# A change to a kernel

A Trainium2 kernel in raw Bass. Each change is traced through the code before it is run; then its result is given, and at the end why.

## The inputs

The reference program's inputs, by name, type and shape:

~~~text
x: float32 [8, 256, 512]
ctx_2048: float32 [8, 256, 512]
mask_BxS2_ff1: float32 [8, 256]
L0_xattn_Wq: float32 [512, 512]
L0_xattn_bq: float32 [512]
L0_xattn_Wk: float32 [512, 512]
L0_xattn_bk: float32 [512]
L0_xattn_Wv: float32 [512, 512]
L0_xattn_bv: float32 [512]
L0_xattn_Wqf: float32 [64, 32]
L0_xattn_Wkf: float32 [64, 32]
L0_xattn_Wo: float32 [512, 512]
L0_xattn_bo: float32 [512]
L0_ffn_w_gate: float32 [2048, 512]
L0_ffn_w_up: float32 [2048, 512]
L0_ffn_w_down: float32 [512, 2048]
L0_ffn_subln_weight: float32 [2048]
~~~

## The kernel

This version passes the check below. Parts that the changes do not touch are left out, as marked.

~~~python
from contextlib import ExitStack
from itertools import groupby
import numpy as np
import concourse.bass as bass
from concourse import mybir
from concourse.alu_op_type import AluOpType as ALU
ACT = mybir.ActivationFunctionType
F32 = mybir.dt.float32
F32R = mybir.dt.float32r
BF16 = mybir.dt.bfloat16
AX_X = mybir.AxisListType.X
P = 128
NB = 8
T = 256
H = 512
KC = H // P
NP = 8
FI = 2048
HF = FI // 2
VW = 66
VP = 68
NT = NB * T // P
WARM = 13
TERNARY_AFTER = ((2, "kv"), (3, "values"), (5, "values"))
Y_ON_DVE = tuple(range(32))
YK_ON_DVE = (30,)
YB_ON_ACT = (27, 28, 29, 31)
HIGH_BANKS = (27, 29, 31)
HALVED = (14, 15)
TAIL = "D9 G12.0:a Q0123 K MG12.0:b,G12.1,D10 S0 S1 G13.0 G13.1 G14.0 G14.1 G15.0 G15.1 B012345 D11 D12 D13 D14 D15"
MAGIC = 12582912.0
COST = {
    "pe": {"kT#.#.#.#": 0.1135, "v#.#.#.#": 0.2285, "kf#.#.#": 0.118, "kv#.#.#.#": 0.06, "qT#.#.#.#": 0.117, "qf#.#.#.#": 0.118,
           "pr#.#.#": 0.229, "at#.#.#": 0.0475, "G#.#": 0.2157, "G#.#.#.#": 0.2157, "U#.#": 0.2157, "U#.#.#.#": 0.2157, "D#.#": 0.2157,
           "oT#.#": 0.109, "xT#.#": 0.109},
    "act": {
        "R#": 0.91, "RR#": 0.96, "Wk.hi#": 0.54, "Wo.hi#": 0.96, "Wq.hi#": 0.96, "Wv.hi#": 0.54, "ctx#.hi#": 0.95, "feat.hi": 0.43,
        "fpad.hi": 0.33, "kT#.#.hi": 0.36, "kv#.#": 0.2, "kvh#.even": 0.33, "kvh#.odd": 0.34, "oT#.hi": 0.49,
        "qT#.#.copy": 0.36, "qT#.#.hi": 0.36, "qf#.#.hi": 0.48, "w#.#.abs": 1.91, "w#.#.fma": 1.99, "xT#.hi": 0.48, "xq#.m": 0.71,
        "yk#": 1.15, "zz#": 1.05,
    },
    "dve": {
        "Wk.lo#": 0.61, "Wo.lo#": 1.16, "Wq.lo#": 1.14, "Wv.lo#": 0.67, "Y#": 1.13, "Z#": 1.14, "am#": 0.6, "ctx#.lo#": 1.13,
        "dn#.#": 0.08, "feat.lo": 0.36, "fpad.lo": 0.34, "kT#.#.lo": 0.39, "kf#.#.rows": 0.67, "kvl#.even": 0.34, "kvl#.odd": 0.34,
        "ln#.#.agg": 0.09, "ln#.#.bst": 0.6, "oT#.lo": 0.6, "on#.#": 0.34, "qT#.#.lo": 0.39, "qf#.#.lo": 0.6, "rd#.#": 0.11, "sx#": 0.12,
        "sy#": 0.08, "v#.#.rows": 0.61, "w#.#.min": 1.14, "w#.#.tern": 0.6, "w#.mean": 0.06, "w#.scale": 0.14, "w#.sum": 0.07, "x#.#": 0.6,
        "xT#.lo": 0.6, "xm#": 0.46, "xn#": 0.46, "xq#.b": 0.33, "y#": 0.66, "y#.#": 0.39, "yb#": 0.6, "yk#": 0.72, "ym#": 1.13,
        "zeros": 0.24,
    },
    "pool": {
        "CW": 0.25, "Y#": 2.33, "c#": 0.22, "cc#": 0.1, "cm#": 0.03, "crs#": 0.18, "kk#": 0.1, "kvh#": 1.5, "kvl#": 1.52,
        "ln#.#.rstd": 0.53, "ln#.#.var": 0.1, "mx#": 0.29, "ones": 0.09, "rs#": 0.47, "so#": 0.16, "ss#": 0.11, "sx#": 0.25, "sxi#": 0.2,
        "syi#": 0.22, "ve#": 0.17, "xbo#": 1.44,
    },
}
LAND = {"xqT#": 2.5, "yqT#": 4.3, "yqT#.#": 3.2}
SLACK = 0.1
URGENT = {}
HOLDS = ("Y", "xbo", "kvh", "kvl")
HELD = ("kk", "kvl", "xn", "xm", "yb", "yk")
def kind(name):
    return "".join("#" if d else "".join(g) for d, g in groupby(name, str.isdigit))
class Plan:
    def __init__(self):
        self.steps = []
        self.index = {}
    def add(self, lane, name, cost, waits, fn, dma=None):
        waits = [w for w in waits if w]
        assert name not in self.index, name
        self.index[name] = len(self.steps)
        self.steps.append((lane, name, cost, waits, fn, dma))
        return name
# ... lines 73 to 78 left out
        for i, (lane, _, _, waits, _, _) in enumerate(self.steps):
# ... lines 80 to 95 left out
        before = list(missing)
# ... lines 97 to 157 left out
        at = {}
# ... lines 159 to 195 left out
        def sync(e):
            run("sp", e)
            e.wait_ge(dma_sems["out"], issued["out"])
        block.sync(sync)
def xattn_bitffn_kernel(nc, x_d, ctx_d, wk_d, wv_d, wq_d, wo_d, feat_d, small_d, bv_d, bo_d, g_d, wg_d, wu_d, wd_d, out_d):
    pl = Plan()
    add = pl.add
    dma_names = ["xqT0", "xqT1", "xqT2", "yqT0", "yqT1", "yqT2", "yqT3"] + [f"yqH{i}.{hh}" for i in HALVED for hh in range(2)]
    with ExitStack() as es:
        def sb(name, shape, dt):
            return es.enter_context(nc.sbuf_tensor(name, shape, dt))
        ps = es.enter_context(nc.psum_tensor("ps", [P, 8, 512], F32))
        small = sb("small", [P, 152], F32)
        eye, bq, bk, mask = small[:, 0:128], small[:, 128:132], small[:, 132:136], small[:, 136:152]
        kvc = sb("kvc", [P, NB, NP, 33], F32)
        cm = sb("cm", [P, 4], F32)
        wsum = sb("wsum", [P, 12], F32)
        wst = sb("wst", [P, 16], F32)
        st = sb("st", [P, 2, NT, 6], F32)
        mv = sb("mv", [P, 2, NT, 2], F32)
        lnv = sb("lnv", [P, 2, NT], F32)
        rstd = sb("rstd", [P, 2, NT], F32)
        tk = sb("tk", [P, 18, NT], F32)
        dn = sb("dn", [P, 2, 16], F32)
        rd = sb("rd", [P, 2, 16], F32)
        AM, SXI, SX, SX3, CC, C2, S0, S1, SS, VE, RS, CRS, M0, M1, MX, SYI, SO, KK = range(18)
        sy = sb("sy", [P, NT], F32)
        es.enter_context(nc.sbuf_tensor("pad352", [P, 88], F32, side="right"))
        fth = es.enter_context(nc.sbuf_tensor("fth", [P, 384], F32R, side="right"))
        ftl = es.enter_context(nc.sbuf_tensor("ftl", [P, 512], F32R, side="right"))
        with ExitStack() as queries:
            wqh = queries.enter_context(nc.sbuf_tensor("wqh", [P, KC, H], F32R, side="right"))
            wql = queries.enter_context(nc.sbuf_tensor("wql", [P, KC, H], F32R, side="right"))
        yqTq = es.enter_context(nc.sbuf_tensor("yqTq", [P, 16, P], BF16, side="right"))
        es.enter_context(nc.sbuf_tensor("kept", [P, 3072], F32, side="right"))
        woh = sb("woh", [P, KC, H], F32R)
        wol = sb("wol", [P, KC, H], F32R)
        qoh = sb("qoh", [P, 1024], F32R)
        qol = sb("qol", [P, 1024], F32R)
        tern = [sb(n, [P, 4 * FI], BF16) for n in ("tg", "tu", "td")]
        g_b = sb("g_b", [P, FI], F32)
        bo_b = sb("bo_b", [P, H], F32)
        xs = sb("xs", [P, NT, H], F32)
        xn = sb("xn", [P, 2, H], F32)
        top = es.enter_context(ExitStack())
        aph = top.enter_context(nc.sbuf_tensor("aph", [P, 2048], F32R))
        apl = top.enter_context(nc.sbuf_tensor("apl", [P, 2048], F32R))
        with ExitStack() as early:
            def sbk(name, shape, dt):
                return early.enter_context(nc.sbuf_tensor(name, shape, dt))
# ... lines 246 to 248 left out
            wkl = sbk("wkl", [P, KC, H], F32R)
            kp = sbk("kp", [P, 2, 1024], F32)
            vt = sbk("vt", [P, 4, NP, VP], F32)
            fpd = sbk("fpd", [P, 256], F32R)
            bv_b = bo_b
            fraw = kp[:, 0, 0:640]
        def sbt(name, shape, dt):
            return top.enter_context(nc.sbuf_tensor(name, shape, dt))
        kvh = sbt("kvh", [P, NP, VW], F32R)
        kvl = sbt("kvl", [P, NP, VW], F32R)
        qy = sbt("qy", [P, 1024], F32R)
        rb = sbt("rb", [P, HF], F32)
        zb = sbt("zb", [P, 3, HF], F32)
# ... lines 262 to 270 left out
        LATE = NT - 3
# ... lines 272 to 274 left out
        def zbuf(u):
            z = zuser[u]
            before = [w for w in range(u) if zuser[w] == z]
            return zbe[:, :] if z == 3 else zb[:, z, :], before[-1] if before else None
        def yqT(i):
            return yqTq[:, :, :] if i == NT - 1 else yqTe[:, i - LATE, :, :] if i in (LATE, LATE + 1) else yqT2[:, i % 2, :, :]
        def f32(ap):
            return ap.bitcast(F32)
        def dma(name, mb, waits, out, in_, sem):
            if sem not in dma_names:
                dma_names.append(sem)
            return add("sp", name, 2.9 * mb, waits, lambda e: e.dma_start(out, in_), sem)
        def mm(name, cost, waits, out, lhsT, rhs, start, stop):
            return add("pe", name, cost, waits, lambda e: e.matmul(out, lhsT, rhs, start=start, stop=stop))
        def act(name, cost, waits, out, in_, func, **kw):
            return add("act", name, cost, waits, lambda e: e.activation(out, in_, func, **kw))
        def tt(lane, name, cost, waits, out, a, b, op):
            return add(lane, name, cost, waits, lambda e: e.tensor_tensor(out, a, b, op))
        def ts(lane, name, cost, waits, out, a, s1, s2, op0, op1):
            return add(lane, name, cost, waits, lambda e: e.tensor_scalar(out, a, s1, s2, op0, op1))
        def stt(name, cost, waits, out, a, s, b, op0, op1):
            return add("dve", name, cost, waits, lambda e: e.scalar_tensor_tensor(out, a, s, b, op0, op1))
        def recip(name, cost, waits, out, a):
            return add("dve", name, cost, waits, lambda e: e.reciprocal(out, a))
        def products(tag, cost, waits, out, left, right, first=True, last=True):
            (lh, ll), (rh, rl) = left, right
            mm(tag + ".0", cost, waits, out, lh, rh, first, False)
            mm(tag + ".1", cost, [], out, lh, rl, False, False)
            return mm(tag + ".2", cost, [], out, ll, rh, False, last)
# ... lines 304 to 308 left out
        slot_user = [[], [], [], []]
        def load_slot(name, s, src):
            return dma(name, 1.0, slot_user[s], slot[s], src, f"slot{s}")
        def split(tag, s, n, hi, lo, loads, war=()):
            w = FI // n
            slot_user[s] = []
            for h in range(n):
                c = slice(w * h, w * h + w)
                waits = [loads[h % len(loads)], *war]
                hh = act(f"{tag}.hi{h}", 0.06 + w * 8.7e-4, waits, hi[:, c], slot[s][:, c], ACT.Copy)
                slot_user[s].append(tt("dve", f"{tag}.lo{h}", 0.07 + w * 1.04e-3, [hh] + waits, lo[:, c], slot[s][:, c], f32(hi[:, c]), ALU.subtract))
            return slot_user[s]
        def flat(t):
            return t[:, :, :].rearrange("p a b -> p (a b)")
        bank_user = {b: [] for b in range(8)}
        listed = []
        turn = [0]
        end1 = "at1.7.2"
        def ctx_load(b, n=1):
            w = KC * T // n
            for h in range(n):
                c = slice(w * h, w * h + w)
                dma(f"ctx{b}.in{h}", 0.5 / n, ctx_lo[b - 2] if b > 1 else [], craw[:, b % 2, c], ctx_d[b][:, c], f"ctx{b % 2}.{h}")
        def ctx_split(b, n=1):
            war = [f"v{b - 2}.1.3.2"] if b > 1 else []
            w = KC * T // n
            ctx_lo[b] = []
            for h in range(n):
                o = slice(w * h, w * h + w)
                c = slice(1024 * (b % 2) + w * h, 1024 * (b % 2) + w * h + w)
                act(f"ctx{b}.hi{h}", 0.06 + w * 8.7e-4, [f"ctx{b}.in{h}"] + war, aph[:, c], craw[:, b % 2, o], ACT.Copy)
                ctx_lo[b].append(tt("dve", f"ctx{b}.lo{h}", 0.07 + w * 1.04e-3, [f"ctx{b}.in{h}", f"ctx{b}.hi{h}"] + war, apl[:, c], craw[:, b % 2, o], f32(aph[:, c]), ALU.subtract))
        ctx_lo = {}
        cw = [slice(H * c, H * c + H) for c in range(KC)]
        def load_piece(c):
            dma(f"Wk.in{c}", 0.25, [], slot[0][:, cw[c]], wk_d[:, cw[c]], f"Wk{c}")
        def load_values(c):
            dma(f"Wv.in{c}", 0.25, [], slot[1][:, cw[c]], wv_d[:, cw[c]], f"Wv{c}")
        ctx_load(0, 4)
        for c in range(KC):
            load_piece(c)
        dma("small", 0.1, [], small[:, :], small_d, "small")
        dma("feat", 0.25, [], fraw, feat_d, "feat")
        for c in range(KC):
            load_values(c)
        dma("bv", 0.25, [], bv_b[:, :], bv_d, "bv")
        ctx_load(1)
        load_slot("Wq", 2, wq_d)
        ctx_split(0, 4)
        Wk_lo = split("Wk", 0, KC, flat(wkh), flat(wkl), [f"Wk.in{c}" for c in range(KC)])
        act("feat.hi", 0.52, ["feat"], fth[:, :], fraw[:, 0:384], ACT.Copy)
        act("fpad.hi", 0.4, ["feat"], fpd[:, :], fraw[:, 384:640], ACT.Copy)
        tt("dve", "fpad.lo", 0.4, ["fpad.hi"], ftl[:, 256:512], fraw[:, 384:640], f32(fpd[:, :]), ALU.subtract)
        tt("dve", "feat.lo", 0.4, ["feat.hi"], ftl[:, 0:256], fraw[:, 0:256], f32(fth[:, 0:256]), ALU.subtract)
        Wv_lo = split("Wv", 1, KC, flat(woh), flat(wol), [f"Wv.in{c}" for c in range(KC)])
        Wq_lo = split("Wq", 2, 2, flat(wqh), flat(wql), ["Wq"])
        dma("g", 1.0, [], g_b[:, :], g_d, "g")
        raw_d = [wg_d, wu_d, wd_d]
        chunk_slot = [3, 0, 1, 2]
        def ternary_load(w):
            for c in range(4):
                s = chunk_slot[c]
                ld = load_slot(f"w{w}.{c}", s, raw_d[w][:, c * 2048:c * 2048 + 2048])
                act(f"w{w}.{c}.abs", 1.85, [ld], tern[w][:, c * 2048:c * 2048 + 2048], slot[s], ACT.Abs, accum_out=wsum[:, 4 * w + c:4 * w + c + 1])
        def ternary(w):
            q = 4 * w
            add("dve", f"w{w}.sum", 0.07, [f"w{w}.{c}.abs" for c in range(4)],
                lambda e: e.tensor_reduce(wst[:, q:q + 1], wsum[:, q:q + 4], AX_X, ALU.add))
            total = ps[:, 6, 511:512]
            mm(f"w{w}.all", 0.25, [f"w{w}.sum", "ones"] + bank_user[6], total, wst[:, q:q + 1].broadcast_to((P, P)), vt[:, 0, 0, 32:33], True, True)
            bank_user[6] = [ts("dve", f"w{w}.mean", 0.1, [f"w{w}.all"], wst[:, q + 2:q + 3], total, 1.0 / (FI * H), 1e-5, ALU.mult, ALU.max)]
            recip(f"w{w}.scale", 0.07, [f"w{w}.mean"], wst[:, q + 3:q + 4], wst[:, q + 2:q + 3])
            for c in range(4):
                s = chunk_slot[c]
                t = tern[w][:, c * 2048:c * 2048 + 2048]
                act(f"w{w}.{c}.fma", 1.95, [f"w{w}.scale", f"w{w}.{c}.abs", "cm0"], slot[s], slot[s], ACT.Identity, scale=wst[:, q + 3:q + 4], bias=cm[:, 0:1])
                ts("dve", f"w{w}.{c}.min", 1.13, [f"w{w}.{c}.fma"], t, slot[s], MAGIC, 1.0, ALU.subtract, ALU.min)
                slot_user[s] = [f"w{w}.{c}.min"]
                add("dve", f"w{w}.{c}.tern", 0.6, [f"w{w}.{c}.min"], lambda e, t=t: e.tensor_scalar(t, t, -1.0, None, ALU.max))
        def means(b, stage):
            if (b, stage) in TERNARY_AFTER:
                w = TERNARY_AFTER.index((b, stage))
                ternary(w)
                if w < 2:
                    ternary_load(w + 1)
        Mg, Mu, Md = wst[:, 2:3], wst[:, 6:7], wst[:, 10:11]
        CW = wst[:, 12:13]
        def biased(tag, oqs, outs, k, bias, copy=None):
            for oq, src in zip(oqs, outs):
                act(f"{tag}.{oq}.hi", 0.4, [k, "small"], qoh[:, T * oq:T * oq + T], src, ACT.Identity, bias=bias[:, oq:oq + 1])
                if copy is not None:
                    act(f"{tag}.{oq}.copy", 0.4, [k, "small"], copy[:, T * oq:T * oq + T], src, ACT.Identity, bias=bias[:, oq:oq + 1])
            los = []
            copies = [f"{tag}.{oq}.copy" for oq in oqs] if copy is not None else []
            for oq, src in zip(oqs, outs):
                qs = slice(T * oq, T * oq + T)
                los.append(stt(f"{tag}.{oq}.lo", 0.4, [f"{tag}.{oqs[-1]}.hi", f"{tag}.{oq}.hi", k, "small"] + copies, qol[:, qs], src, bias[:, oq:oq + 1], f32(qoh[:, qs]), ALU.add, ALU.subtract))
            return los
        def keys(b):
            c0 = 1024 * (b % 2)
            first = b == 0
            banks = (0, 1, 2, 3) if first else (2, 2, 3, 3) if b % 2 else (0, 0, 1, 1)
            order = [(oq, kc) for kc in range(1, KC) for oq in range(4)] if first else [(oq, kc) for oq in range(4) for kc in range(KC)]
            outs = [ps[:, banks[oq], 256 * (0 if first else oq % 2):256 * (0 if first else oq % 2) + 256] for oq in range(4)]
            if first:
                for z, waits in enumerate((["ctx0.hi0", "Wk.hi0"], [ctx_lo[0][0]], [Wk_lo[0]])):
                    for oq in range(4):
                        ws = slice(P * oq, P * oq + P)
                        left, right = (wkl if z == 2 else wkh)[:, 0, ws], (apl if z == 1 else aph)[:, c0:c0 + T]
                        mm(f"kT0.{oq}.0.{z}", 0.12, waits if oq == 0 else [], outs[oq], left, right, z == 0, False)
            for oq, kc in order:
                waits = [ctx_lo[b][kc * len(ctx_lo[b]) // KC], Wk_lo[kc]]
                if kc == 0 and oq % 2 == 0:
                    waits += bank_user[banks[oq]]
                ws = slice(P * oq, P * oq + P)
                cs = slice(c0 + T * kc, c0 + T * kc + T)
                k = products(f"kT{b}.{oq}.{kc}", 0.12, waits, outs[oq], (wkh[:, kc, ws], wkl[:, kc, ws]), (aph[:, cs], apl[:, cs]), kc == 0, kc == KC - 1)
                if kc == KC - 1 and (first or oq % 2):
                    oqs = (oq,) if first else (oq - 1, oq)
                    bank_user[banks[oq]] = biased(f"kT{b}", oqs, [outs[z] for z in oqs], k, bk)
        def values(b, t):
            c0 = 1024 * (b % 2)
            out = ps[:, 4 + t, :]
            calls = []
            for kc in range(KC):
                cs = slice(c0 + T * kc + P * t, c0 + T * kc + P * t + P)
                for z in range(3):
                    def call(kc=kc, cs=cs, z=z):
                        waits = [Wv_lo[kc]] + ctx_lo[b] + (bank_user[4 + t] if kc == z == 0 else [])
                        left, right = apl if z == 2 else aph, wol if z == 1 else woh
                        last = kc == KC - 1 and z == 2
                        k = mm(f"v{b}.{t}.{kc}.{z}", 0.23, waits, out, left[:, cs], right[:, kc, :], kc == z == 0, last)
                        if last:
                            dst = vt[:, (2 * b + t) % 4, :, :].rearrange("p a (c d) -> p a c d", c=2)[:, :, :, 0:32]
                            src = out.rearrange("p (a c d) -> p a c d", a=NP, c=2)
                            bvv = bv_b[:, :].rearrange("p (a c d) -> p a c d", a=NP, c=2)
                            bank_user[4 + t] = [tt("dve", f"v{b}.{t}.rows", 0.62, [k, "bv", "ones"], dst, src, bvv, ALU.add)]
                    calls.append(call)
            return calls
        def features(b):
            for t in range(2):
                for hf in range(2):
                    bank = (2 - 2 * t if b % 2 == 0 else 2 * t) + hf
                    for q in (2 * hf, 2 * hf + 1):
                        out = ps[:, bank, 256 * (q % 2):256 * (q % 2) + 256]
                        i = 2 * b + t
                        waits = [f"kT{b}.{q}.lo", "feat.lo"] + (bank_user[bank] if q % 2 == 0 else [])
                        qs = slice(T * q + P * t, T * q + P * t + P)
                        k = products(f"kf{i}.{q}", 0.118, waits, out, (qoh[:, qs], qol[:, qs]), (fth[:, 0:256], ftl[:, 0:256]))
                    bank_user[bank] = [ts("dve", f"kf{i}.{hf}.rows", 0.66, [k, "small", "fpad.lo"], kp[:, t, 512 * hf:512 * hf + 512], ps[:, bank, :], 0.0, mask[:, i:i + 1], ALU.max, ALU.mult)]
        def kv(b):
            calls = []
            for half in range(2):
                for pr in range(4 * half, 4 * half + 4):
                    for t in range(2):
                        for hd in range(2):
                            def call(half=half, pr=pr, t=t, hd=hd):
                                i = 2 * b + t
                                waits = [f"kf{i}.{half}.rows", f"v{b}.{t}.rows"] + (bank_user[6 + half] if pr % 4 == t == hd == 0 else [])
                                rows = slice(64 * hd, 64 * hd + 64)
                                out = ps[rows, 6 + half, 33 * (pr % 4):33 * (pr % 4) + 33]
                                left, right = kp[:, t, P * pr + 64 * hd:P * pr + 64 * hd + 64], vt[:, i % 4, pr, 33 * hd:33 * hd + 33]
                                k = add("pe", f"kv{b}.{pr}.{t}.{hd}", 0.06, waits, lambda e: e.matmul(out, left, right, start=t == 0, stop=t == 1, tile_position=(0, 64 * hd)))
                                if pr % 4 == 3 and t == hd == 1:
                                    src = ps[:, 6 + half, 0:132].rearrange("p (c d) -> p c d", c=4)
                                    bank_user[6 + half] = [act(f"kv{b}.{half}", 0.3, [f"kv{b}.{pr}.{t}.0", k], kvc[:, b, 4 * half:4 * half + 4, :], src, ACT.Copy)]
                            calls.append(call)
            return calls
        def bank():
            if listed:
                return listed.pop(0)
            turn[0] += 1
            return 4 + (turn[0] - 1) % 4
        def ln_stats(w, i, ready):
            add("dve", f"ln{w}.{i}.bst", 0.61, ready, lambda e: e.bn_stats(st[:, w, i, :], xs[:, i, :]))
            add("dve", f"ln{w}.{i}.agg", 0.08, [f"ln{w}.{i}.bst"], lambda e: e.bn_aggr(mv[:, w, i, :], st[:, w, i, :]))
            ts("pool", f"ln{w}.{i}.var", 0.25, [f"ln{w}.{i}.agg"], lnv[:, w, i:i + 1], mv[:, w, i, 1:2], 1.0, 1e-5, ALU.mult, ALU.add)
            return tt("pool", f"ln{w}.{i}.rstd", 0.47, [f"ln{w}.{i}.var", "cm1"], rstd[:, w, i:i + 1], lnv[:, w, i:i + 1], cm[:, 1:2], ALU.pow)
        def ln1(a):
            for t in range(2):
                i = 2 * a + t
                r = ln_stats(0, i, [f"x{a}"])
                war = [f"oT{i - 2}.3"] if a else [f"warm{WARM - 1}"]
                ts("dve", f"xn{i}", 0.34, [r, f"ln0.{i}.agg"] + war, xn[:, t, :], xs[:, i, :], mv[:, 0, i, 0:1], rstd[:, 0, i:i + 1], ALU.subtract, ALU.mult)
        def transposes(tag, t, waits):
            b = bank()
            for kc in range(KC):
                out, src = ps[:, b, P * kc:P * kc + P], xn[:, t, P * kc:P * kc + P]
                add("pe", f"{tag}.{kc}", 0.11, (waits + bank_user[b] + ["small"]) if kc == 0 else [], lambda e, out=out, src=src: e.transpose(out, src, eye))
            return b, f"{tag}.3"
        def s1(a, t):
            i = 2 * a + t
            b, k = transposes(f"xT{i}", t, [f"xn{i}"])
            src = ps[:, b, :].rearrange("p (a c) -> p a c", a=KC)
            def cols(z):
                return z[:, 0:1024].rearrange("p (a c) -> p a c", a=KC)[:, :, P * t:P * t + P]
            act(f"xT{i}.hi", 0.5, [k], cols(aph), src, ACT.Copy)
            bank_user[b] = [tt("dve", f"xT{i}.lo", 0.62, [k, f"xT{i}.hi"], cols(apl), src, f32(cols(aph)), ALU.subtract)]
        def s2(a, halves=range(2)):
            for o2 in halves:
                b = bank()
                for oq in (2 * o2, 2 * o2 + 1):
                    out = ps[:, b, 256 * (oq % 2):256 * (oq % 2) + 256]
                    ws = slice(P * oq, P * oq + P)
                    for kc in range(KC):
                        waits = []
                        if kc == 0:
                            waits = Wq_lo + [f"xT{2 * a}.lo", f"xT{2 * a + 1}.lo"] + (bank_user[b] if oq % 2 == 0 else [])
                        cs = slice(T * kc, T * kc + T)
                        k = products(f"qT{a}.{oq}.{kc}", 0.1077, waits, out, (wqh[:, kc, ws], wql[:, kc, ws]), (aph[:, cs], apl[:, cs]), kc == 0, kc == KC - 1)
                bank_user[b] = biased(f"qT{a}", (2 * o2, 2 * o2 + 1), [ps[:, b, 0:256], ps[:, b, 256:512]], k, bq, qy if a > 1 else None)
                if a > 1:
                    qs = slice(512 * o2, 512 * o2 + 512)
                    dma(f"qx{a}.{o2}", 0.125, bank_user[b], f32(qoh[64:128, qs]), f32(qol[0:64, qs]), f"qx{o2}")
                    dma(f"qy{a}.{o2}", 0.125, bank_user[b], f32(qy[0:64, qs]), f32(qol[64:128, qs]), f"qy{o2}")
        def features_of(a):
            return (flat(wkh), flat(wkl)) if a == 0 else (aph[:, :], apl[:, :])
        def s3(a, quads=range(4)):
            fh, fl = features_of(a)
            for q in quads:
                b = bank()
                for hf in range(2):
                    out = ps[:, b, 256 * hf:256 * hf + 256]
                    one = slice(P * hf, P * hf + P)
                    qs = slice(T * q, T * q + T)
                    war = bank_user[b] if hf == 0 else []
                    if a < 2:
                        k = products(f"qf{a}.{q}.{hf}", 0.1077, [f"qT{a}.{q}.lo"] + war, out, (fpd[:, one], ftl[:, 256 + P * hf:384 + P * hf]), (qoh[:, qs], qol[:, qs]))
                    else:
                        both = qy if hf else qoh
                        mm(f"qf{a}.{q}.{hf}.0", 0.1077, [f"qx{a}.{q // 2}", f"qy{a}.{q // 2}"] + war, out, fth[:, 256:384], both[:, qs], True, False)
                        k = mm(f"qf{a}.{q}.{hf}.1", 0.1077, [], out, ftl[:, 256 + P * hf:384 + P * hf], both[:, qs], False, True)
                cs = slice(512 * q, 512 * q + 512)
                act(f"qf{a}.{q}.hi", 0.5, [k], fh[:, cs], ps[:, b, :], ACT.Relu)
                bank_user[b] = [stt(f"qf{a}.{q}.lo", 0.62, [k, f"qf{a}.{q}.hi"], fl[:, cs], ps[:, b, :], 0.0, f32(fh[:, cs]), ALU.max, ALU.subtract)]
        def kv_blocks(a):
            war = [f"at{2 * a - 1}.7.2"] if a else []
            for nm, r, c in (("even", 0, 0), ("odd", 64, 33)):
                src = kvc[r:r + 64, a, :, :]
                hi, lo = kvh[r:r + 64, :, c:c + 33], kvl[r:r + 64, :, c:c + 33]
                act(f"kvh{a}.{nm}", 0.4, [f"kv{a}.0", f"kv{a}.1", "kvh0"] + war, hi, src, ACT.Copy)
                tt("dve", f"kvl{a}.{nm}", 0.35, [f"kvh{a}.{nm}", "kvl0"] + war, lo, src, f32(hi), ALU.subtract)
        def s4(a, t, cost=0.032):
            i = 2 * a + t
            calls = []
            for half in range(2):
                def first(half=half):
                    return bank()
                cell = {}
                for p4 in range(4):
                    pr = 4 * half + p4
                    cs = slice(T * pr + P * t, T * pr + P * t + P)
                    for z in range(3):
                        def call(half=half, pr=pr, p4=p4, z=z, cs=cs, cell=cell):
                            waits = []
                            if p4 == 0 and z == 0:
                                cell["b"] = bank()
                                waits = bank_user[cell["b"]] + [f"kvl{a}.even", f"kvl{a}.odd"]
                            if z == 0 and pr % 2 == 0:
                                waits = waits + [f"qf{a}.{pr // 2}.lo"]
                            b = cell["b"]
                            out = ps[:, b, VP * p4:VP * p4 + VW]
                            left = features_of(a)[z == 2]
                            right = kvl if z == 1 else kvh
                            mm(f"at{i}.{pr}.{z}", cost, waits, out, left[:, cs], right[:, pr, :], z == 0, z == 2)
                            if p4 == 3 and z == 2:
                                rows(half, b, f"at{i}.{pr}.{z}")
                        calls.append(call)
            def rows(half, b, k):
                src = ps[:, b, 0:4 * VP].rearrange("p (c d) -> p c d", c=4)
                d = slice(8 * half, 8 * half + 8)
                den = dn[:, t, d].rearrange("p (c d) -> p c d", c=4)
                add("dve", f"dn{i}.{half}", 0.08, [k], lambda e: e.tensor_scalar(den, src[:, :, 32:34], 1e-8, None, ALU.add))
                recip(f"rd{i}.{half}", 0.12, [f"dn{i}.{half}"], rd[:, t, d], dn[:, t, d])
                dst = xn[:, t, 256 * half:256 * half + 256].rearrange("p (c d e) -> p c d e", c=4, d=2)
                num = src.rearrange("p c (d e) -> p c d e", d=2)[:, :, :, 0:32]
                sc = rd[:, t, d].rearrange("p (c d) -> p c d", c=4).unsqueeze(3).broadcast_to((P, 4, 2, 32))
                bank_user[b] = [tt("dve", f"on{i}.{half}", 0.35, [k, f"rd{i}.{half}"], dst, num, sc, ALU.mult)]
            return calls
        def s5(a, t):
            i = 2 * a + t
            tt("pool", f"xbo{i}", 1.23, [f"xn{i}", "bo"], xs[:, i, :], xs[:, i, :], bo_b[:, :], ALU.add)
            b, k = transposes(f"oT{i}", t, [f"on{i}.0", f"on{i}.1"])
            cs = slice(512 * t, 512 * t + 512)
            act(f"oT{i}.hi", 0.5, [k], qoh[:, cs], ps[:, b, :], ACT.Copy)
            bank_user[b] = [tt("dve", f"oT{i}.lo", 0.62, [k, f"oT{i}.hi"], qol[:, cs], ps[:, b, :], f32(qoh[:, cs]), ALU.subtract)]
        def col(k, i):
            return tk[:, k, i:i + 1]
        def s6(a, t):
            i = 2 * a + t
            b = bank()
            for kc in range(KC):
                cs = slice(512 * t + P * kc, 512 * t + P * kc + P)
                waits = [f"oT{i}.lo"] + Wo_lo + bank_user[b] if kc == 0 else []
                k = products(f"pr{i}.{kc}", 0.2138, waits, ps[:, b, :], (qoh[:, cs], qol[:, cs]), (woh[:, kc, :], wol[:, kc, :]), kc == 0, kc == KC - 1)
            bank_user[b] = [tt("dve", f"x1.{i}", 0.62, [k, f"xbo{i}"], xs[:, i, :], ps[:, b, :], xs[:, i, :], ALU.add)]
            r = ln_stats(1, i, [f"x1.{i}"])
# ... lines 606 to 618 left out
        def gate_up(i, h):
            calls = []
            base = 4 if 2 * i + h in HIGH_BANKS else 0
            for w, nm, b0 in ((0, "G", base), (1, "U", base + 2)):
                for kc in range(KC):
                    for n in range(2):
                        def call(w=w, nm=nm, b0=b0, kc=kc, n=n):
                            waits = []
                            if kc == 0 and n == 0:
                                waits = bank_user[b0] + bank_user[b0 + 1] + [f"xqT{i}"] + [f"w{w}.{c}.tern" for c in range(4)]
                            o = FI * kc + HF * h + 512 * n
                            last = kc == KC - 1 and n == 1
                            name = f"{nm}{i}.{h}" if last else f"{nm}{i}.{h}.{kc}.{n}"
                            mm(name, 0.2138, waits, ps[:, b0 + n, :], xqT[:, i % 3, kc, :], tern[w][:, o:o + 512], kc == 0, kc == KC - 1)
                            if last:
                                gate_rows() if nm == "G" else up_rows()
# ... lines 635 to 640 left out
            def gate_rows():
                g = ps[:, base:base + 2, :].rearrange("p a b -> p (a b)")
                act(f"R{u}", 0.95, [f"G{i}.{h}", r_war], r_[:, :], g, ACT.Relu)
                bank_user[base] = bank_user[base + 1] = [f"R{u}"]
                act(f"RR{u}", 0.97, [f"R{u}"], r_[:, :], r_[:, :], ACT.Square)
            def up_rows():
                war = [f"yb{z_before}"] if z_before is not None else [end1, f"at{NT - 1}.7.2"] if u == 27 else [end1]
                bank_user[base + 2] = bank_user[base + 3] = [tt("dve", f"Z{u}", 1.15, [f"U{i}.{h}", f"RR{u}"] + war, zs, ps[:, base + 2:base + 4, :].rearrange("p a b -> p (a b)"), r_[:, :], ALU.mult)]
                quick = u in Y_ON_DVE
                act(f"zz{u}", 1.07, [f"Z{u}"], r_[:, :], zs, ACT.Square, accum_out=col(S0 + h, i))
                tt("dve" if quick else "pool", f"Y{u}", 1.15 if quick else 2.3, [f"Z{u}", f"zz{u}", "g"], zs, zs, g_b[:, HF * h:HF * h + HF], ALU.mult)
                add("dve", f"ym{u}", 1.15, [f"Y{u}"], lambda e: e.tensor_reduce(col(M0 + h, i), zs, AX_X, ALU.max, apply_absolute_value=True))
                if h:
                    quantize()
# ... lines 655 to 686 left out
        def down(i):
# ... lines 688 to 691 left out
            for j, c in [(j, c) for js in (range(0, 8), range(8, 16)) for c in range(n) for j in js]:
                def call(j=j, c=c):
                    waits = []
                    if j == 0:
                        cell[c] = bank()
                        waits = [f"yqT{i}.0" if i in HALVED else f"yqT{i}"] + [f"w2.{z}.tern" for z in range(4)] + bank_user[cell[c]]
                    if j == 8 and i in HALVED:
                        waits = [f"yqT{i}.1"]
                    b = cell[c]
                    k = mm(f"D{i}.{j}" if c == n - 1 else f"D{i}.{j}.{c}", 0.2138 / n, waits, ps[:, b, 0:w], yqT(i)[:, j, :], tern[2][:, 512 * j + w * c:512 * j + w * c + w], j == 0, j == 15)
                    if j == 15:
                        cs = slice(w * c, w * c + w)
                        tag = f"{i}" if n == 1 else f"{i}.{c}"
                        bank_user[b] = [stt(f"y{tag}", 0.7 / n, [k, f"so{i}", f"ln1.{i}.bst", f"xm{i}"], xs[:, i, cs], ps[:, b, 0:w], col(SO, i), xs[:, i, cs], ALU.mult, ALU.add)]
                        dma(f"out{tag}", 0.25 / n, [f"y{tag}"], out_d[i // 2, :, i % 2, cs], xs[:, i, cs], "out")
                calls.append(call)
            return calls
        def mix(main, side, lag=0, end=0):
            side = list(side)
            left, room = len(side), len(main) - lag - end
            for n, call in enumerate(main):
                call()
                k = n - lag + 1
                while side and k > 0 and left - len(side) < (left * k + room - 1) // room:
                    side.pop(0)()
            for call in side:
                call()
# ... lines 719 to 722 left out
        ternary_load(0)
        last = NB - 1
        for b in range(NB):
            keys(b)
            if b == last:
                break
            if b:
                mix(kv(b - 1), [])
            means(b, "kv")
            if b >= 1:
                ctx_load(b + 1)
# ... lines 734 to 740 left out
            if b == 5:
                ts("pool", "CW", 0.3, ["w0.mean", "w1.mean"], CW, Mg, Mg, Mu, ALU.mult, ALU.mult)
                load_slot("Wo", 3, wo_d)
                for n in range(6):
                    dma(f"x{n}", 0.5, slot_user[n // 2], xs[:, 2 * n:2 * n + 2, :], x_d[n], f"x{n}")
            if b == 5:
                ln1(0)
        add("pool", "kvh0", 0.5, ctx_lo[last], lambda e: e.memset(f32(kvh[:, :, :]), 0.0))
        add("pool", "kvl0", 0.5, ctx_lo[last], lambda e: e.memset(f32(kvl[:, :, :]), 0.0))
        listed += [4, 5, 0, 1]
        mix(kv(last - 1), [])
        s1(0, 0)
        s1(0, 1)
        kv_blocks(0)
        features(last)
        s2(0)
        listed += [2, 3, 0, 1]
        s3(0, (0, 1))
        main = values(last, 0) + values(last, 1)
        mix(main[:6], [])
        s3(0, (2, 3))
        listed += [2, 3, 0, 1]
        mix(main[6:], s4(0, 0, 0.1) + s4(0, 1, 0.1), 4)
        left = kv(last)
        mix(left[:16], [])
        dma("bo", 0.25, [f"v{last}.0.rows", f"v{last}.1.rows"], bo_b[:, :], bo_d, "bo")
        Wo_lo = split("Wo", 3, 2, flat(woh), flat(wol), ["Wo"], [f"v{last}.1.3.2"])
        for n in range(6, NB):
            dma(f"x{n}", 0.5, slot_user[n // 2], xs[:, 2 * n:2 * n + 2, :], x_d[n], f"x{n}")
        listed += [4, 5, 6, 7, 4, 5, 6, 7]
        s5(0, 0)
        s5(0, 1)
        mix(left[16:], [])
        ln1(1)
        s6(0, 0)
# ... lines 776 to 779 left out
        kv_blocks(1)
        for p in range(NB - 2):
            a, n = p + 1, p + 2
            early = (0, 1) if p == 0 else ()
# ... lines 784 to 786 left out
            if p:
                kv_blocks(a)
            side = s4(a, 0) + s4(a, 1)
            side.insert(36, lambda: s5(a, 0))
            main = gate_up(2 * p, 1) + (down(2 * p - 1) if 0 < p < NB - 3 else []) + gate_up(2 * p + 1, 0) + gate_up(2 * p + 1, 1)
# ... lines 792 to 803 left out
        def part(word):
            word, _, z = word.partition(":")
            if z != "b":
                rest[word] = gate_up(int(word[1:3]), int(word[4])) if word[0] == "G" else down(int(word[1:]))
            return rest[word][:8] if z == "a" else rest[word][8:] if z == "b" else rest[word]
# ... lines 809 to 825 left out
        sems = {lane: es.enter_context(nc.semaphore(f"s_{lane}")) for lane in ("pe", "act", "dve", "pool", "sp")}
        dma_sems = {n: es.enter_context(nc.semaphore(f"q_{n}")) for n in dma_names}
        with nc.Block() as block:
            pl.emit(nc, block, sems, dma_sems)
_INS = ["x", "ctx", "wk", "wv", "wq", "wo", "feat", "small", "bv", "bo", "g", "wg", "wu", "wd"]
def kernel(**inputs):
# ... lines 832 to 835 left out
    a = {k: _np.asarray(v) for k, v in inputs.items()}
    def rows(w, k):
        return w.T.reshape(k, P, -1).transpose(1, 0, 2).reshape(P, -1)
    def wide(v):
        return _np.broadcast_to(v, (P, v.size))
    def cols(v):
        return v.reshape(-1, P).T
    feat = _np.zeros((P, 640), _np.float32)
# ... lines 844 to 847 left out
    small = _np.concatenate([_np.eye(P, dtype=_np.float32), cols(a["L0_xattn_bq"]), cols(a["L0_xattn_bk"]), cols(a["mask_BxS2_ff1"].reshape(-1))], 1)
# ... lines 849 to 859 left out
    for name in _INS:
        v = _np.ascontiguousarray(laid[name])
        arrays[f"in_{name}_dram"] = v
        args.append(nc.dram_tensor(f"in_{name}_dram", v.shape, _mybir.dt.from_np(v.dtype), kind="ExternalInput").ap())
    args.append(nc.dram_tensor("out_0_dram", (NB, P, 2, H), _mybir.dt.float32, kind="ExternalOutput").ap())
# ... lines 865 to 868 left out
~~~

## The check

Each version is built for the chip and then run in the instruction-level simulator with its race detector on. The run must end, and the outputs must be finite and agree with the reference within bounds. A version can fail by a data race, a semaphore race, a deadlock, NaN or inf, wrong values, a read of memory that it has not written, or a refusal by the build. The simulator fills memory that was never written with NaN and refuses most reads of bytes that still belong to an earlier tile. The race detector takes semaphore waits and drains, with what follows from them, as order. Queue order serves between TensorE's matmuls and transposes, except in the row-tile case below; on another engine it does not order a compute instruction's write after an earlier compute instruction's read, whatever the distance. It also counts as data races, when nothing orders them, two engines on one PSUM bank and 32-partition quadrant, reads included; two matmuls from different row tiles of one tiling mode into one bank and quadrant; and two Pool instructions in which different Q7 cores both read or both write the same 16 partitions, the cores being counted from each operand's start partition. A wait on an engine's compute instruction covers its earlier compute instructions. Most reads of SBUF or PSUM bytes last written under another tensor's name are refused, padding included.

## Change 1, to the kernel above

~~~diff
--- before.py
+++ after.py
@@ -30,18 +30,18 @@
 TAIL = "D9 G12.0:a Q0123 K MG12.0:b,G12.1,D10 S0 S1 G13.0 G13.1 G14.0 G14.1 G15.0 G15.1 B012345 D11 D12 D13 D14 D15"
 MAGIC = 12582912.0
 COST = {
-    "pe": {"kT#.#.#.#": 0.1135, "v#.#.#.#": 0.2285, "kf#.#.#": 0.118, "kv#.#.#.#": 0.06, "qT#.#.#.#": 0.117, "qf#.#.#.#": 0.118,
+    "pe": {"kT#.#.#.#": 0.1135, "v#.#.#.#": 0.2285, "kf#.#.#.#": 0.015, "kv#.#.#.#": 0.06, "qT#.#.#.#": 0.117, "qf#.#.#.#": 0.118,
            "pr#.#.#": 0.229, "at#.#.#": 0.0475, "G#.#": 0.2157, "G#.#.#.#": 0.2157, "U#.#": 0.2157, "U#.#.#.#": 0.2157, "D#.#": 0.2157,
            "oT#.#": 0.109, "xT#.#": 0.109},
     "act": {
         "R#": 0.91, "RR#": 0.96, "Wk.hi#": 0.54, "Wo.hi#": 0.96, "Wq.hi#": 0.96, "Wv.hi#": 0.54, "ctx#.hi#": 0.95, "feat.hi": 0.43,
-        "fpad.hi": 0.33, "kT#.#.hi": 0.36, "kv#.#": 0.2, "kvh#.even": 0.33, "kvh#.odd": 0.34, "oT#.hi": 0.49,
+        "fpad.hi": 0.33, "kT#.#.all": 0.36, "feat.raw": 0.33, "kv#.#": 0.2, "kvh#.even": 0.33, "kvh#.odd": 0.34, "oT#.hi": 0.49,
         "qT#.#.copy": 0.36, "qT#.#.hi": 0.36, "qf#.#.hi": 0.48, "w#.#.abs": 1.91, "w#.#.fma": 1.99, "xT#.hi": 0.48, "xq#.m": 0.71,
         "yk#": 1.15, "zz#": 1.05,
     },
     "dve": {
         "Wk.lo#": 0.61, "Wo.lo#": 1.16, "Wq.lo#": 1.14, "Wv.lo#": 0.67, "Y#": 1.13, "Z#": 1.14, "am#": 0.6, "ctx#.lo#": 1.13,
-        "dn#.#": 0.08, "feat.lo": 0.36, "fpad.lo": 0.34, "kT#.#.lo": 0.39, "kf#.#.rows": 0.67, "kvl#.even": 0.34, "kvl#.odd": 0.34,
+        "dn#.#": 0.08, "fpad.lo": 0.34, "kf#.#.rows": 0.39, "kvl#.even": 0.34, "kvl#.odd": 0.34,
         "ln#.#.agg": 0.09, "ln#.#.bst": 0.6, "oT#.lo": 0.6, "on#.#": 0.34, "qT#.#.lo": 0.39, "qf#.#.lo": 0.6, "rd#.#": 0.11, "sx#": 0.12,
         "sy#": 0.08, "v#.#.rows": 0.61, "w#.#.min": 1.14, "w#.#.tern": 0.6, "w#.mean": 0.06, "w#.scale": 0.14, "w#.sum": 0.07, "x#.#": 0.6,
         "xT#.lo": 0.6, "xm#": 0.46, "xn#": 0.46, "xq#.b": 0.33, "y#": 0.66, "y#.#": 0.39, "yb#": 0.6, "yk#": 0.72, "ym#": 1.13,
@@ -221,7 +221,8 @@
         AM, SXI, SX, SX3, CC, C2, S0, S1, SS, VE, RS, CRS, M0, M1, MX, SYI, SO, KK = range(18)
         sy = sb("sy", [P, NT], F32)
         es.enter_context(nc.sbuf_tensor("pad352", [P, 88], F32, side="right"))
-        fth = es.enter_context(nc.sbuf_tensor("fth", [P, 384], F32R, side="right"))
+        fkr = es.enter_context(nc.sbuf_tensor("fkr", [P, 256], F32, side="right"))
+        fth = es.enter_context(nc.sbuf_tensor("fth", [P, 128], F32R, side="right"))
         ftl = es.enter_context(nc.sbuf_tensor("ftl", [P, 512], F32R, side="right"))
         with ExitStack() as queries:
             wqh = queries.enter_context(nc.sbuf_tensor("wqh", [P, KC, H], F32R, side="right"))
@@ -230,6 +231,8 @@
         es.enter_context(nc.sbuf_tensor("kept", [P, 3072], F32, side="right"))
         woh = sb("woh", [P, KC, H], F32R)
         wol = sb("wol", [P, KC, H], F32R)
+        with ExitStack() as keys_place:
+            kT = keys_place.enter_context(nc.sbuf_tensor("kT", [P, 1024], F32))
         qoh = sb("qoh", [P, 1024], F32R)
         qol = sb("qol", [P, 1024], F32R)
         tern = [sb(n, [P, 4 * FI], BF16) for n in ("tg", "tu", "td")]
@@ -356,10 +359,10 @@
         load_slot("Wq", 2, wq_d)
         ctx_split(0, 4)
         Wk_lo = split("Wk", 0, KC, flat(wkh), flat(wkl), [f"Wk.in{c}" for c in range(KC)])
-        act("feat.hi", 0.52, ["feat"], fth[:, :], fraw[:, 0:384], ACT.Copy)
+        act("feat.raw", 0.43, ["feat"], fkr[:, :], fraw[:, 0:256], ACT.Copy)
+        act("feat.hi", 0.3, ["feat"], fth[:, :], fraw[:, 256:384], ACT.Copy)
         act("fpad.hi", 0.4, ["feat"], fpd[:, :], fraw[:, 384:640], ACT.Copy)
         tt("dve", "fpad.lo", 0.4, ["fpad.hi"], ftl[:, 256:512], fraw[:, 384:640], f32(fpd[:, :]), ALU.subtract)
-        tt("dve", "feat.lo", 0.4, ["feat.hi"], ftl[:, 0:256], fraw[:, 0:256], f32(fth[:, 0:256]), ALU.subtract)
         Wv_lo = split("Wv", 1, KC, flat(woh), flat(wol), [f"Wv.in{c}" for c in range(KC)])
         Wq_lo = split("Wq", 2, 2, flat(wqh), flat(wql), ["Wq"])
         dma("g", 1.0, [], g_b[:, :], g_d, "g")
@@ -370,13 +373,13 @@
                 s = chunk_slot[c]
                 ld = load_slot(f"w{w}.{c}", s, raw_d[w][:, c * 2048:c * 2048 + 2048])
                 act(f"w{w}.{c}.abs", 1.85, [ld], tern[w][:, c * 2048:c * 2048 + 2048], slot[s], ACT.Abs, accum_out=wsum[:, 4 * w + c:4 * w + c + 1])
-        def ternary(w):
+        def ternary(w, b):
             q = 4 * w
             add("dve", f"w{w}.sum", 0.07, [f"w{w}.{c}.abs" for c in range(4)],
                 lambda e: e.tensor_reduce(wst[:, q:q + 1], wsum[:, q:q + 4], AX_X, ALU.add))
-            total = ps[:, 6, 511:512]
-            mm(f"w{w}.all", 0.25, [f"w{w}.sum", "ones"] + bank_user[6], total, wst[:, q:q + 1].broadcast_to((P, P)), vt[:, 0, 0, 32:33], True, True)
-            bank_user[6] = [ts("dve", f"w{w}.mean", 0.1, [f"w{w}.all"], wst[:, q + 2:q + 3], total, 1.0 / (FI * H), 1e-5, ALU.mult, ALU.max)]
+            total = ps[:, b, 511:512]
+            mm(f"w{w}.all", 0.25, [f"w{w}.sum", "ones"] + bank_user[b], total, wst[:, q:q + 1].broadcast_to((P, P)), vt[:, 0, 0, 32:33], True, True)
+            bank_user[b] = [ts("dve", f"w{w}.mean", 0.1, [f"w{w}.all"], wst[:, q + 2:q + 3], total, 1.0 / (FI * H), 1e-5, ALU.mult, ALU.max)]
             recip(f"w{w}.scale", 0.07, [f"w{w}.mean"], wst[:, q + 3:q + 4], wst[:, q + 2:q + 3])
             for c in range(4):
                 s = chunk_slot[c]
@@ -388,7 +391,7 @@
         def means(b, stage):
             if (b, stage) in TERNARY_AFTER:
                 w = TERNARY_AFTER.index((b, stage))
-                ternary(w)
+                ternary(w, 2 if stage == "kv" else 6)
                 if w < 2:
                     ternary_load(w + 1)
         Mg, Mu, Md = wst[:, 2:3], wst[:, 6:7], wst[:, 10:11]
@@ -407,7 +410,7 @@
         def keys(b):
             c0 = 1024 * (b % 2)
             first = b == 0
-            banks = (0, 1, 2, 3) if first else (2, 2, 3, 3) if b % 2 else (0, 0, 1, 1)
+            banks = (0, 1, 2, 3) if first else (6, 6, 7, 7)
             order = [(oq, kc) for kc in range(1, KC) for oq in range(4)] if first else [(oq, kc) for oq in range(4) for kc in range(KC)]
             outs = [ps[:, banks[oq], 256 * (0 if first else oq % 2):256 * (0 if first else oq % 2) + 256] for oq in range(4)]
             if first:
@@ -425,7 +428,7 @@
                 k = products(f"kT{b}.{oq}.{kc}", 0.12, waits, outs[oq], (wkh[:, kc, ws], wkl[:, kc, ws]), (aph[:, cs], apl[:, cs]), kc == 0, kc == KC - 1)
                 if kc == KC - 1 and (first or oq % 2):
                     oqs = (oq,) if first else (oq - 1, oq)
-                    bank_user[banks[oq]] = biased(f"kT{b}", oqs, [outs[z] for z in oqs], k, bk)
+                    bank_user[banks[oq]] = [act(f"kT{b}.{z}.all", 0.4, [k, "small"], kT[:, T * z:T * z + T], outs[z], ACT.Identity, bias=bk[:, z:z + 1]) for z in oqs]
         def values(b, t):
             c0 = 1024 * (b % 2)
             out = ps[:, 4 + t, :]
@@ -447,31 +450,40 @@
             return calls
         def features(b):
             for t in range(2):
-                for hf in range(2):
-                    bank = (2 - 2 * t if b % 2 == 0 else 2 * t) + hf
-                    for q in (2 * hf, 2 * hf + 1):
-                        out = ps[:, bank, 256 * (q % 2):256 * (q % 2) + 256]
-                        i = 2 * b + t
-                        waits = [f"kT{b}.{q}.lo", "feat.lo"] + (bank_user[bank] if q % 2 == 0 else [])
-                        qs = slice(T * q + P * t, T * q + P * t + P)
-                        k = products(f"kf{i}.{q}", 0.118, waits, out, (qoh[:, qs], qol[:, qs]), (fth[:, 0:256], ftl[:, 0:256]))
-                    bank_user[bank] = [ts("dve", f"kf{i}.{hf}.rows", 0.66, [k, "small", "fpad.lo"], kp[:, t, 512 * hf:512 * hf + 512], ps[:, bank, :], 0.0, mask[:, i:i + 1], ALU.max, ALU.mult)]
+                i = 2 * b + t
+                for q in range(4):
+                    for r in range(4):
+                        for c in range(2):
+                            waits = [f"kT{b}.{q}.all", "feat.raw"] + (bank_user[r] if t == q == c == 0 else [])
+                            o = T * q + P * t + 64 * c
+                            left, right = kT[32 * r:32 * r + 32, o:o + 64], fkr[32 * r:32 * r + 32, 64 * r:64 * r + 64]
+                            out = ps[64 * c:64 * c + 64, r, 256 * t + 64 * q:256 * t + 64 * q + 64]
+                            add("pe", f"kf{i}.{q}.{r}.{c}", 0.015, waits, lambda e, out=out, left=left, right=right, at=(32 * r, 64 * c): e.matmul(out, left, right, start=True, stop=True, tile_position=at))
+            for t in range(2):
+                i = 2 * b + t
+                for r in range(4):
+                    dst = kp[:, t, :].rearrange("p (q r f) -> p r q f", q=4, r=4)[:, r]
+                    src = ps[:, r, 256 * t:256 * t + 256].rearrange("p (q f) -> p q f", q=4)
+                    ready = [f"kf{2 * b + 1}.3.{r}.0", f"kf{2 * b + 1}.3.{r}.1", "small", "feat.raw", "feat.hi", "fpad.lo"]
+                    rows = [ts("dve", f"kf{i}.{r}.rows", 0.4, ready, dst, src, 0.0, mask[:, i:i + 1], ALU.max, ALU.mult)]
+                    bank_user[r] = bank_user[r] + rows if t else rows
         def kv(b):
             calls = []
+            base = 6 if b == NB - 1 else 0
             for half in range(2):
                 for pr in range(4 * half, 4 * half + 4):
                     for t in range(2):
                         for hd in range(2):
                             def call(half=half, pr=pr, t=t, hd=hd):
                                 i = 2 * b + t
-                                waits = [f"kf{i}.{half}.rows", f"v{b}.{t}.rows"] + (bank_user[6 + half] if pr % 4 == t == hd == 0 else [])
+                                waits = [f"kf{i}.{r}.rows" for r in range(4)] + [f"v{b}.{t}.rows"] + (bank_user[base + half] if pr % 4 == t == hd == 0 else [])
                                 rows = slice(64 * hd, 64 * hd + 64)
-                                out = ps[rows, 6 + half, 33 * (pr % 4):33 * (pr % 4) + 33]
+                                out = ps[rows, base + half, 33 * (pr % 4):33 * (pr % 4) + 33]
                                 left, right = kp[:, t, P * pr + 64 * hd:P * pr + 64 * hd + 64], vt[:, i % 4, pr, 33 * hd:33 * hd + 33]
                                 k = add("pe", f"kv{b}.{pr}.{t}.{hd}", 0.06, waits, lambda e: e.matmul(out, left, right, start=t == 0, stop=t == 1, tile_position=(0, 64 * hd)))
                                 if pr % 4 == 3 and t == hd == 1:
-                                    src = ps[:, 6 + half, 0:132].rearrange("p (c d) -> p c d", c=4)
-                                    bank_user[6 + half] = [act(f"kv{b}.{half}", 0.3, [f"kv{b}.{pr}.{t}.0", k], kvc[:, b, 4 * half:4 * half + 4, :], src, ACT.Copy)]
+                                    src = ps[:, base + half, 0:132].rearrange("p (c d) -> p c d", c=4)
+                                    bank_user[base + half] = [act(f"kv{b}.{half}", 0.3, [f"kv{b}.{pr}.{t}.0", k], kvc[:, b, 4 * half:4 * half + 4, :], src, ACT.Copy)]
                             calls.append(call)
             return calls
         def bank():
@@ -536,7 +548,7 @@
                         k = products(f"qf{a}.{q}.{hf}", 0.1077, [f"qT{a}.{q}.lo"] + war, out, (fpd[:, one], ftl[:, 256 + P * hf:384 + P * hf]), (qoh[:, qs], qol[:, qs]))
                     else:
                         both = qy if hf else qoh
-                        mm(f"qf{a}.{q}.{hf}.0", 0.1077, [f"qx{a}.{q // 2}", f"qy{a}.{q // 2}"] + war, out, fth[:, 256:384], both[:, qs], True, False)
+                        mm(f"qf{a}.{q}.{hf}.0", 0.1077, [f"qx{a}.{q // 2}", f"qy{a}.{q // 2}"] + war, out, fth[:, :], both[:, qs], True, False)
                         k = mm(f"qf{a}.{q}.{hf}.1", 0.1077, [], out, ftl[:, 256 + P * hf:384 + P * hf], both[:, qs], False, True)
                 cs = slice(512 * q, 512 * q + 512)
                 act(f"qf{a}.{q}.hi", 0.5, [k], fh[:, cs], ps[:, b, :], ACT.Relu)
@@ -747,19 +759,19 @@
                 ln1(0)
         add("pool", "kvh0", 0.5, ctx_lo[last], lambda e: e.memset(f32(kvh[:, :, :]), 0.0))
         add("pool", "kvl0", 0.5, ctx_lo[last], lambda e: e.memset(f32(kvl[:, :, :]), 0.0))
-        listed += [4, 5, 0, 1]
+        listed += [4, 5, 6, 7]
         mix(kv(last - 1), [])
         s1(0, 0)
         s1(0, 1)
         kv_blocks(0)
         features(last)
         s2(0)
-        listed += [2, 3, 0, 1]
+        listed += [0, 1, 2, 3]
         s3(0, (0, 1))
         main = values(last, 0) + values(last, 1)
         mix(main[:6], [])
         s3(0, (2, 3))
-        listed += [2, 3, 0, 1]
+        listed += [0, 1, 2, 3]
         mix(main[6:], s4(0, 0, 0.1) + s4(0, 1, 0.1), 4)
         left = kv(last)
         mix(left[:16], [])
~~~

### Trace

1. Hunks, in order.
 - COST: keys renamed for `kf#.#.#.#`, `kT#.#.all`, `feat.raw`.
 - `fth` (384 columns) becomes `fkr` (256, F32) plus `fth` (128, F32R).
 - `kT` [P,1024] F32 is opened in a stack that closes at once, just before `qoh`.
 - `feat.hi` is narrowed, `feat.raw` added, `feat.lo` removed.
 - `ternary(w, b)` takes a bank: 2 at stage "kv", otherwise 6.
 - `keys` uses banks 6,6,7,7 for b>0 and one ACT write into `kT`.
 - `features` becomes 32x64 tiles into banks 0..3, with its rows afterwards.
 - `kv` uses base 0, or 6 for b=7.
 - `s3` reads `fth[:, :]`; the `listed` bank lists change.

2. COST names. `kind("kf3.2.1.0")` gives `kf#.#.#.#`, `kind("kT1.0.all")` gives `kT#.#.all`, and `kf3.1.rows` still matches. The printed references to the removed `kT*.lo` and `feat.lo` are gone. How `run` and `emit` use the costs is left out.

3. Right-side space. The old `fth` takes 1536 bytes; `fkr` plus `fth` take 1024 + 512 = 1536. Later tensors keep their addresses, and there is no growth.

4. Who writes `fkr` and `fth`? `feat.raw` copies `fraw[:, 0:256]` into all of `fkr`; `feat.hi` copies `fraw[:, 256:384]` into all of `fth`. `s3` formerly read `fth[:, 256:384]`, which held that same piece. `ftl[:, 0:256]` is now unwritten, but the printed readers begin at column 256.

5. `fraw` lies inside `kp[:, 0, 0:640]`. Could a feature row overwrite it too early? Its readers are `feat.raw`, `feat.hi`, `fpad.hi` and `fpad.lo`. The rows' `ready` list names "feat.raw", "feat.hi" and "fpad.lo", and `fpad.lo` waits for `fpad.hi`. All four are covered.

6. `kT` against `qoh`. `kT` takes 4096 bytes; after its stack closes `qoh` takes the same 4096. The first `qoh` write shown is `qT0.*.hi` in `s2(0)`, called after `features(last)`. It waits for a `qT0` matmul that sits behind every `kf14` and `kf15` matmul on TensorE, and a wait covers earlier instructions. Those are the last `kT` reads, and they come before the bytes change name. The earlier ACT writes of `kT` are ordered through the same `kf` waits. After that only `qoh` is read.

7. `kT` reuse between trips. `kT{b}.z.all` waits for `k`, the final matmul of its key group, which is issued after `features(b-1)`. So the earlier reads of `kT` are covered at b=1, b=4 and b=7.

8. `keys` banks.
 - Trip b=0: banks 0..3 receive one group each, and `bank_user[z]` becomes `kT0.z.all`.
 - Trip b=1: oq 0 and 1 go to bank 6, columns 0 and 256. Order is oq outermost, so the group of oq 0 ends before the `start` of oq 1; the Trainium skill (PSUM page) says that flag clears bits, not data. Both ACT reads wait for the `k` of oq=1, so none overlaps a write to bank 6.
 - Trip b=4 waits for `bank_user[6]`, set at `keys(3)` or replaced by `w1.mean`; `w1.all` itself waited for the old users. Trip b=7 is alike, through w2 at b=5 and `keys(6)`.

9. Shape and meaning of `kf`. Left is `kT[32r:32r+32, o:o+64]`, right is `fkr[32r:32r+32, 64r:64r+64]`, so the output is 64x64 on partitions 64c. Position `(32r, 64c)` agrees with both start partitions; the Trainium skill (TensorE page) ties row position to the SBUF start and column position to the PSUM start, at 0/32/64/96. Both operands are F32. Dropping the other rows requires a block-diagonal `feat`; its filling is left out, but head width 32 against 64 features, four per 128 rows, fits. Formerly column 64r+f of block q landed in `kp` at 256q+64r+f. The view `(q r f) -> p r q f` at r with source column 256t+64q+f lands at the same place.

10. Do row tiles collide in PSUM? Row tile r writes only bank r. At q=0, r goes 0,1,2,3 into four banks; c=0 and c=1 share the row tile and differ in quadrants. Later q and t in bank r are the same row tile again. Different row tiles therefore never share a bank and quadrant.

11. First use of each bank by `features`. The wait `bank_user[r] if t == q == c == 0` is on the first `kf` into bank r.
 - b=0: `kT0.r.all`.
 - b=3: banks 0 and 1 carry `kv2.0` and `kv2.1`; banks 2 and 3 carry the rows of `features(2)`.
 - b=2: bank 2 carries `w0.mean`.
 - b=7: `kv6.*` and the rows of `features(6)`.
 The c=1 matmul stands behind c=0 on the queue.

12. Rows against later writes of the bank. Both t rows wait for `kf{2b+1}.3.r.0` and `.1`, the last matmuls of bank r, so DVE never reads a bank still being written. `bank_user[r]` becomes the t=0 row, then t=0 plus t=1. For b<7 `kv(b)` enters bank 0 with both rows of r=0 and bank 1 with both of r=1. Each kv call also waits for all four `kf{i}.r.rows`, covering the scattered `kp` columns that it reads.

13. `kp` write after read: rows of `features(b)` wait for `kf` matmuls. Is `kv(b-1)` ahead of them? `mix(kv(b-1), [])` precedes the rest of the trip, and for b=7 `mix(kv(last - 1), [])` precedes `features(last)`. The call site of `features(b)` for b<7 is among left-out lines.

14. `ternary`. At (2, "kv") bank 2 holds both rows of `features(1)`, and `w0.all` waits for them. At (3, "values") and (5, "values") bank 6 holds the two `kT` copies. Only column 511 is used, and `w*.mean` becomes the next wait.

15. Tail banks. `s1` takes 4 and 5; `s2(0)` takes 6 and 7, whose users are `kT7.*.all`. `s3` quads 0,1 take 0,1 and quads 2,3 take 2,3, whose users are the `features(7)` rows. `values(7)` uses 4 and 5, with users `xT*.lo`. The four halves of `s4` take 0..3 behind `qf0.*.lo`. `kv(7)` with base 6 waits for `qT0.*.lo`, which wait for the `.hi` reads. Then `s5` takes 4 and 5 and `s6` 6, behind `kv7.0`. Every list is consumed exactly, so `turn` does not shift.

16. Deadlock: every new wait names a step added earlier (`feat.raw` before `features`, `kT*.all` before `kf`, rows before `kv`), so the change adds no wait that runs against the printed order. The scheduling in `run` and `emit` is left out.

17. Weighing: no fault was followed to a failure. The riskiest new access is the set of row-tiled `kf` writes into banks 0..3; `out = ps[64 * c:64 * c + 64, r, ...]` keeps row tiles apart, and `ready` with `bank_user[r] + rows` separates them from readers. The `kT`/`qoh` overlay comes next, closed by the `qT0` wait. Remaining doubt is the builder's acceptance of 32x64 fp32 tiles at row 96. The forecast is a pass.

Verdict before the run: it passes the check (chance of passing: 84 in 100).

### Result

The version passed the check.

## Why change 1 passed

A near version failed with a data race:

~~~text
PsumBankConflict: PSUM bank conflict (core 0): DVE READ(ps) and the earlier PE WRITE(ps) both use PSUM bank 0, partitions 0-31, and nothing orders them: the earlier instruction is PE instruction #142 and engine DVE is only synchronized with PE instructions through #111.
Prior Instruction I-208 :  PE Matmult out=[dt.float32@ps_set+448:[[4096, 64], [1, 64]]] in=[dt.float32@fkr_set:[[256, 32], [1, 64]], dt.float32@kT_set+896:[[1024, 32], [1, 64]]] start_tensor_calc=True stop_tensor_calc=True tile_size=(32, 64) tile_position=(0, 0)  update:S[s_pe]++1
[cut]
~~~

From that version to this one:

~~~diff
--- before.py
+++ after.py
@@ -460,8 +460,10 @@
                             out = ps[64 * c:64 * c + 64, r, 256 * t + 64 * q:256 * t + 64 * q + 64]
                             add("pe", f"kf{i}.{q}.{r}.{c}", 0.015, waits, lambda e, out=out, left=left, right=right, at=(32 * r, 64 * c): e.matmul(out, left, right, start=True, stop=True, tile_position=at))
+            for t in range(2):
+                i = 2 * b + t
                 for r in range(4):
                     dst = kp[:, t, :].rearrange("p (q r f) -> p r q f", q=4, r=4)[:, r]
                     src = ps[:, r, 256 * t:256 * t + 256].rearrange("p (q f) -> p q f", q=4)
-                    ready = [f"kf{i}.3.{r}.0", f"kf{i}.3.{r}.1", "small", "feat.raw", "feat.hi", "fpad.lo"]
+                    ready = [f"kf{2 * b + 1}.3.{r}.0", f"kf{2 * b + 1}.3.{r}.1", "small", "feat.raw", "feat.hi", "fpad.lo"]
                     rows = [ts("dve", f"kf{i}.{r}.rows", 0.4, ready, dst, src, 0.0, mask[:, i:i + 1], ALU.max, ALU.mult)]
                     bank_user[r] = bank_user[r] + rows if t else rows
~~~

The change could most easily have broken in banks 0 to 3, which each hold both token halves. In bank r, t=0 fills columns 0 to 255 and t=1 fills 256 to 511, so a VectorE read of the t=0 half meets TensorE writes of the t=1 half in one bank and quadrant.

The line that keeps it right is `ready = [f"kf{2 * b + 1}.3.{r}.0", f"kf{2 * b + 1}.3.{r}.1", ...]`. Both row reads of bank r wait for that bank's last two matmuls.

The near version waited on `f"kf{i}.3.{r}.1"`. Its message names out `ps+448` = 256·1 + 64·3 in bank 0 and `kT+896` = 256·3 + 128, which is `kf{2b+1}.3.0.0`; b is 0, as `keys(0)`, `features(0)` and `keys(1)` alone issue 48 + 64 + 48 = 160 matmuls, more than 142, so it is `kf1.3.0.0`. Each t issues 4·4·2 = 32 matmuls. `kf0.3.0.1` stands at index 25 and `kf1.3.0.0` at 56, 31 apart, as are #111 and #142. The reader is therefore very likely `kf0.0.rows`, though the message does not print its name.

The rule is in the check, the message and the Trainium skill's PSUM page: two engines on one bank and quadrant need an order, even at disjoint columns. Re-entry to the bank is held by `bank_user[r] = bank_user[r] + rows if t else rows`.

The trace in hindsight. The forecast was right. Step 12 decided it: both t rows wait for the last matmuls of bank r, which is exactly what the near version lacked; step 17 names `ready` and `bank_user[r] + rows`.

Steps 7 and 11 rest on the call site of `features(b)` for b<7, which is left out; step 13 says so. Step 14 likewise needs the left-out call of the "values" stage. Step 15's "Every list is consumed exactly" is printed for the four-entry lists, but the eight-entry list shows only three takers, two in `s5` and one in `s6`.

Step 9's block-diagonal `feat` was a guess; the pass bears it out. The pass also settles step 17's doubt about 32x64 fp32 tiles at row 96. A run on a chip: not run.

To carry over. When a change packs two groups of matmul outputs into one PSUM bank and quadrant, check that each VectorE or ScalarE read there waits for the last matmul of both groups, not only for those that wrote the columns it reads, or that the other group's matmuls wait for the read.
